# A change to a kernel

A Trainium2 kernel in Tile. Each change is traced through the code before it is run; then its result is given, and at the end why.

## The inputs

From the reference program:

~~~python
kernel_name = 'mk_adaln_d1_jaxref_r2_e56152'
_drawn_inputs = setup_inputs
def setup_inputs(seed: int=0):
    np.random.seed(seed)
    _w = jnp.asarray
    def _L0_attn_setup():
        import jax, jax.numpy as jnp
        import numpy as np
        EPS = 1e-12
        key = jax.random.key(seed)
        k1, k2 = jax.random.split(key)
        b, n, d = (4, 2048, 512)
        x = jax.random.normal(k1, (b, n, d), dtype=jnp.float32)
        W_qkva = jax.random.normal(k2, (3 * d, d), dtype=jnp.float32) * 0.02
        gamma = jnp.ones((d,), dtype=jnp.float32)
        return {'x': x, 'W_qkva': W_qkva, 'gamma': gamma}
    _L0_attn_in = _L0_attn_setup()
    def _L0_ffn_setup():
        import jax, jax.numpy as jnp
        import numpy as np
        BLOCK = 16
        _GRID = jnp.array([0.0, 0.5, 1.0, 1.5, 2.0, 3.0, 4.0, 6.0], dtype=jnp.float32)
        _MID = jnp.array([0.25, 0.75, 1.25, 1.75, 2.5, 3.5, 5.0], dtype=jnp.float32)
        def fp4_quant_dequant(x):
            shape = x.shape
            xb = x.reshape(shape[:-1] + (shape[-1] // BLOCK, BLOCK))
            scale = jnp.max(jnp.abs(xb), axis=-1, keepdims=True) / 6.0
            scale = jnp.maximum(scale, jnp.float32(1e-12))
            xn = xb / scale
            idx = jnp.searchsorted(_MID, jnp.abs(xn))
            q = _GRID[idx] * jnp.sign(xn) * scale
            return q.reshape(shape)
        def fp4_linear(x, w):
            xq = fp4_quant_dequant(x)
            wq = fp4_quant_dequant(w)
            return jnp.einsum('bsk,nk->bsn', xq, wq)
        key = jax.random.key(seed)
        k1, k2, k3, k4 = jax.random.split(key, 4)
        H, I = (512, 1408)
        x = jax.random.normal(k1, (4, 2048, H), dtype=jnp.float32)
        w_gate = jax.random.normal(k2, (I, H), dtype=jnp.float32) * 0.02
        w_up = jax.random.normal(k3, (I, H), dtype=jnp.float32) * 0.02
        w_down = jax.random.normal(k4, (H, I), dtype=jnp.float32) * 0.02
        return {'x': x, 'w_gate': w_gate, 'w_up': w_up, 'w_down': w_down}
    _L0_ffn_in = _L0_ffn_setup()
    _L0_c = _w((lambda *s: np.random.randn(*s).astype(np.float32) * 0.05)(2, 512))
    _L0_wmod = _w((lambda *s: np.random.randn(*s).astype(np.float32) * 0.05)(512, 6 * 512) * 512 ** (-0.5))
    _d = {'L0_attn_x': _L0_attn_in['x'], 'L0_attn_W_qkva': _L0_attn_in['W_qkva'], 'L0_attn_gamma': _L0_attn_in['gamma'], 'L0_ffn_w_gate': _L0_ffn_in['w_gate'], 'L0_ffn_w_up': _L0_ffn_in['w_up'], 'L0_ffn_w_down': _L0_ffn_in['w_down'], 'L0_c': _L0_c, 'L0_wmod': _L0_wmod}
    _x0 = _d['L0_attn_x']
    _d['L0_attn_x'] = jax.random.normal(jax.random.fold_in(jax.random.key(seed), 1), (2, 4096, 512), dtype=_x0.dtype)
    del _x0
    return _d
def setup_inputs(seed=0):
    import zlib
    import numpy as np
    out = dict(_drawn_inputs(seed))
    spreads = {'L0_attn_gamma': (1.0, 0.6)}
    factors = {'L0_ffn_w_gate': 2.689}
    for name, (base, spread) in spreads.items():
        noise = np.random.default_rng([zlib.crc32(name.encode()), seed]).standard_normal(out[name].shape)
        drawn = base * np.exp(spread * noise) if base else spread * noise
        out[name] = jnp.asarray(drawn.astype(out[name].dtype))
    for name, factor in factors.items():
        out[name] = (out[name] * factor).astype(out[name].dtype)
    return out
~~~

## The kernel

This version passes the check below. Parts that the changes do not touch are left out, as marked.

~~~python
from contextlib import ExitStack
import concourse.bass as bass
import concourse.tile as tile
from concourse import mybir
from concourse._compat import with_exitstack
F32 = mybir.dt.float32
F16 = mybir.dt.float16
BF16 = mybir.dt.bfloat16
U16 = mybir.dt.uint16
AF = mybir.ActivationFunctionType
ALU = mybir.AluOpType
AX = mybir.AxisListType
PSUM = bass.MemoryType.PSUM
DRAM = bass.MemoryType.DRAM
P = 128
D = 512
KC = D // P
B = 2
N = 4096
INTER = 1408
IC = INTER // P
QB = 16
NBX = D // QB
NBH = INTER // QB
TB = 512
BPB = N // TB
NBLK = B * BPB
NT = B * N // P
CHUNKS = [(0, 512), (512, 1024), (1024, 1408)]
WIDE = [(j, n1 - n0) for j, (n0, n1) in enumerate(CHUNKS)]
TIE = 1.0 + 3.0 * 2.0**-23
UNTIE = 1.0 - 3.0 * 2.0**-23
MAGIC = 2.0**22
FLOOR = 1.25 * MAGIC
WPEAK = 2.0**11
XGAIN = 2.0**8
# ... lines 37 to 49 left out
):
    nc = tc.nc
    V, A, G, T, S = nc.vector, nc.scalar, nc.gpsimd, nc.tensor, nc.sync
    const = ctx.enter_context(tc.tile_pool(name="const", bufs=1))
    work = ctx.enter_context(tc.tile_pool(name="work", bufs=2))
    small = ctx.enter_context(tc.tile_pool(name="small", bufs=3))
    dram = ctx.enter_context(tc.tile_pool(name="dram", bufs=1, space=DRAM))
    psm = ctx.enter_context(tc.tile_pool(name="psm", bufs=1, space=PSUM))
    pst = ctx.enter_context(tc.tile_pool(name="pst", bufs=2, space=PSUM))
    modd = [dram.tile([B, D], F32, name=f"modd_{s}") for s in range(6)]
    def ctile(shape, dtype, name, tag=None):
        return const.tile(shape, dtype, name=name, tag=tag or name)
    def bank(j, shape=(P, TB)):
        return psm.tile(list(shape), F32, name="mm", tag=f"mm{j}")
    def side(shape):
        return pst.tile(list(shape), F32, name="sd", tag="sd")
    mhalf = ctile([P, 4], F32, "mhalf")
    V.memset(mhalf, -0.5)
    phalf = ctile([P, 4], F32, "phalf")
# ... lines 69 to 71 left out
    def blocks(ap):
        return ap.rearrange("p (b k) -> p b k", k=QB)
    def spread(ap, nb):
        return ap.unsqueeze(2).to_broadcast([P, nb, QB])
    def flat(ap):
        return ap.rearrange("p a d -> p (a d)")
    ring = None
    def quant(src, sb, rt, nb, hl, late=False):
        inv = small.tile([P, nb], F32, name="inv", tag=f"inv{nb}", bufs=2)
        V.reciprocal(inv, sb)
        sh = small.tile([P, nb], BF16, name="sh", tag=f"sh{nb}", bufs=2)
        A.activation(sh, sb, AF.Copy, scale=rt)
        yield
        pool, w = (ring, INTER) if nb == NBH else (work, D)
        xn = pool.tile([P, w], F32, name="xn", tag=f"xn{w}", bufs=1)[:, : nb * QB]
        V.tensor_tensor(blocks(xn), blocks(src), spread(inv, nb), ALU.mult)
        sl = small.tile([P, nb], F32, name="sl", tag=f"sl{nb}", bufs=2)
# ... lines 89 to 91 left out
        she = pool.tile([P, w], BF16, name="she", tag=f"she{w}", bufs=1)[:, : nb * QB]
# ... lines 93 to 96 left out
        A.activation(a, xn, AF.Abs, scale=MAGIC)
        if late:
            A.activation(blocks(she), spread(sh, nb), AF.Copy, scale=WPEAK)
        sle = pool.tile([P, w], F16, name="sle", tag=f"sle{w}", bufs=1)[:, : nb * QB]
        A.activation(blocks(sle), spread(sl, nb), AF.Copy, scale=WPEAK)
        yield
        V.scalar_tensor_tensor(out=xn, in0=a, scalar=FLOOR, in1=xn, op0=ALU.max, op1=ALU.add)
        yield
        nq = hl[:, 0, :]
        V.scalar_tensor_tensor(out=nq, in0=a, scalar=FLOOR, in1=xn, op0=ALU.max, op1=ALU.subtract)
# ... lines 107 to 110 left out
    def run(steps):
        for _ in steps:
            pass
    def act_scales(am, nb, gain, ncol, got):
        sb = small.tile([P, nb], F32, name="sb", tag=f"sb{nb}", bufs=2)
        V.tensor_scalar(sb, am, 6e-12, TIE / 6.0, ALU.max, ALU.mult)
        rms = small.tile([P, 1], F32, name="rms", tag=f"rms{nb}")
        V.tensor_reduce(rms, sb, AX.X, ALU.max)
        rt = small.tile([P, 1], F32, name="rt", tag=f"rt{nb}")
        V.reciprocal(rt, rms)
        u = small.tile([P, ncol], F32, name="u", tag=f"u{nb}", bufs=5)
        A.activation(u, gain, AF.Copy, scale=rms)
        got += [sb, rt, u]
    def block_max(am, src):
        V.tensor_reduce(
            am, src.rearrange("p (b k) -> p b k", k=QB), AX.X, ALU.max, apply_absolute_value=True
        )
    def moments(xt):
        st = small.tile([P, 6], F32, name="st", tag="st")
        V.bn_stats(st, xt)
        return st
    def mean_rstd(st):
        mv = small.tile([P, 2], F32, name="mv", tag="mv", bufs=5)
        V.bn_aggr(mv, st)
        rstd = small.tile([P, 1], F32, name="rstd", tag="rstd", bufs=5)
        G.tensor_scalar(rstd, mv[:, 1:2], 1e-5, None, ALU.add)
        G.tensor_tensor(rstd, rstd, mhalf[:, 0:1], ALU.pow)
        return mv[:, 0:1], rstd
    def center(xt, mean, scale):
        h = load_tile()
        V.scalar_tensor_tensor(
            out=h, in0=xt, scalar=mean, in1=scale, op0=ALU.subtract, op1=ALU.mult
        )
        return h
    def shift(h, rstd, by):
        V.scalar_tensor_tensor(out=h, in0=h, scalar=rstd, in1=by, op0=ALU.mult, op1=ALU.add)
    def new_hl():
        return work.tile([P, 2, D], F16, name="hl", tag="hl", bufs=4)
    def load_tile():
        return work.tile([P, D], F32, name="ld", tag="ld", bufs=6)
    pa = ExitStack()
    apool = pa.enter_context(tc.tile_pool(name="apool", bufs=1))
    def atile(shape, dtype, name, bufs=1):
        return apool.tile(shape, dtype, name=name, tag=name, bufs=bufs)
    scratch = [ctile([P, INTER * KC], F32, f"scratch{j}", tag=f"weights{j}") for j in range(3)]
    def piece(j, n, w):
        return scratch[j][:, n * D : (n + w) * D]
    wm = {}
    for s, (j, n) in {1: (0, 0), 0: (0, KC), 2: (1, 0), 3: (1, KC), 4: (0, 0), 5: (0, KC)}.items():
        wm[s] = piece(j, n, KC).rearrange("p (k e) -> p k e", k=KC)
    wq = {divmod(n, 3): piece(2, n, 1) if n < 11 else piece(1, 2 * KC, 1) for n in range(12)}
    cT = atile([P, KC, B], F32, "cT")
    sc = atile([P, KC, B], F32, "sc")
    with nc.allow_non_contiguous_dma(reason="c is 4 KB"):
        for b in range(B):
            S.dma_start(cT[:, :, b], c[b].rearrange("(k p) -> p k", p=P))
    warm = atile([P, 4], F32, "warm")
    A.activation(warm, mhalf, AF.Sigmoid)
    A.activation(sc, cT, AF.Sigmoid)
    V.tensor_mul(sc, sc, cT)
    def load_part(e, part):
        S.dma_start(wq[e, part], w_qkva[part * D + e * P : part * D + (e + 1) * P, :])
    def load_mod(s, pieces=1):
        w = KC // pieces
        for k in range(0, KC, w):
            S.dma_start(
                wm[s][:, k : k + w, :],
                wmod[k * P : (k + w) * P, s * D : (s + 1) * D].rearrange("(k p) e -> p k e", p=P),
            )
    def mod_spread(s, b):
        pm = side((P, D))
        for k in range(KC):
            T.matmul(
                pm,
                sc[:, k, b : b + 1].to_broadcast([P, P]),
                wm[s][:, k, :],
                start=k == 0,
                stop=k == KC - 1,
            )
        return pm
    def mod_rows(s):
        pm = side((P, D))
        for k in range(KC):
            T.matmul(pm[:B, :], sc[:, k, :], wm[s][:, k, :], start=k == 0, stop=k == KC - 1)
        return s, pm[:B, :]
    def mod_columns(s):
        pm = side((P, KC, B))
        for e in range(KC):
            for k in range(KC):
                T.matmul(
                    pm[:, e, :],
                    wm[s][:, k, e * P : (e + 1) * P],
                    sc[:, k, :],
                    start=k == 0,
                    stop=k == KC - 1,
                )
        return pm
    def signed_floor(dst, src, mag):
        A.activation(mag, src, AF.Abs)
        V.tensor_scalar(dst, src, 0.0, 2.0, ALU.is_ge, ALU.mult)
        V.tensor_scalar(mag, mag, 0.25, None, ALU.max)
        V.scalar_tensor_tensor(
            out=dst, in0=dst, scalar=1.0, in1=mag, op0=ALU.subtract, op1=ALU.mult
        )
    def mod_store(s, pm, tag="row"):
        row = apool.tile([B, D], F32, name="row", tag=tag, bufs=1)
        if s == 5:
            signed_floor(row, pm, apool.tile([B, D], F32, name="mag", tag="y", bufs=3))
        else:
            A.activation(row, pm, AF.Copy, bias=1.0 if s in (1, 4) else 0.0)
        G.dma_start(modd[s], row)
    def mod_load(s, b, tag):
        t = ctile([P, D], F32, f"mod{s}_{b}", tag=tag)
        S.dma_start(t, modd[s][b : b + 1, :].to_broadcast([P, D]))
        return t
    gam = ctile([P, D], F32, "gam", tag="mod_gb")
    wqT = atile([P, 2 * KC, 3 * D], F16, "wqT")
    us = atile([P, KC, 3], F32, "us")
    rs = atile([P, KC, 3], F32, "rs")
    gq = atile([P, KC, B], F32, "gq")
    def load_qkva(e):
        for part in (2, 1, 0):
            load_part(e, part)
    def gamma_qkva(e, part, engine=G):
        engine.tensor_tensor(wq[e, part], wq[e, part], gam, ALU.mult)
    def square_qkva(e, part):
        sq = work.tile([P, D], BF16, name="sq", tag="sq", bufs=1)
        A.activation(sq, wq[e, part], AF.Square, accum_out=us[:, e, part : part + 1])
    def inverse_qkva(e, a=0, b=3):
        V.tensor_scalar(rs[:, e, a:b], us[:, e, a:b], 1e-36, 2.0**-28, ALU.max, ALU.mult)
        G.tensor_tensor(rs[:, e, a:b], rs[:, e, a:b], mhalf[:, : b - a], ALU.pow)
    def scale_qkva(e):
        inverse_qkva(e)
        gain_qkva(e)
    def gain_qkva(e):
        V.tensor_scalar(
            us[:, e, :], us[:, e, :], 1e-36, 2.0**-28 / (XGAIN * XGAIN), ALU.max, ALU.mult
        )
        G.tensor_tensor(us[:, e, :], us[:, e, :], phalf[:, :3], ALU.pow)
    whl = {}
    def hi_qkva(e, part, on_act):
        w = wq[e, part]
        hl = whl[e, part] = new_hl()
        rsc = rs[:, e, part : part + 1]
        if on_act:
            A.activation(hl[:, 0, :], w, AF.Copy, scale=rsc)
        else:
            V.tensor_scalar(hl[:, 0, :], w, rsc, None, ALU.mult)
    def lo_qkva(e, part):
        w = wq[e, part]
        hl = whl.pop((e, part))
        r = part * KC + e
        V.scalar_tensor_tensor(
            out=hl[:, 1, :],
            in0=w,
            scalar=rs[:, e, part : part + 1],
            in1=hl[:, 0, :],
            op0=ALU.mult,
            op1=ALU.subtract,
        )
        S.dma_start_transpose(wqT[:, :, r * P : (r + 1) * P], flat(hl))
    PARTS = (2, 1, 0)
    xld, xstat, xh, xrows = {}, {}, {}, {}
    def norm_load(g):
        i, t = divmod(g, KC)
        if i not in xrows:
            xrows[i] = apool.tile([P, KC, D], F32, name="xr", tag="xr", bufs=4)
        xld[g] = xrows[i][:, t, :]
        b, t0 = divmod(g * P, N)
        S.dma_start(xld[g], x[b, t0 : t0 + P, :])
    def norm_moments(g):
        xstat[g] = moments(xld[g])
    def norm_stats(g):
        xstat[g] = mean_rstd(xstat[g])
    def norm_center(g):
        xh[g] = center(xld.pop(g), xstat[g][0], ca[g * P // N])
    def norm_shift(g):
        shift(xh[g], xstat.pop(g)[1], sa[g * P // N])
    def norm_square(g):
        h = xh[g]
        sq = work.tile([P, D], BF16, name="sq", tag="sq", bufs=1)
        ss = small.tile([P, 1], F32, name="ss", tag="ss")
        A.activation(sq, h, AF.Square, accum_out=ss)
        xh[g] = h, ss
    def norm_gain(g, engine=V):
        h, ss = xh[g]
        engine.tensor_scalar(ss, ss, 1e-24, 1.0 / (D * XGAIN * XGAIN), ALU.max, ALU.mult)
        rn = small.tile([P, 1], F32, name="rn", tag="rn")
        G.tensor_tensor(rn, ss, mhalf[:, 0:1], ALU.pow)
        xh[g] = h, rn
    def norm_hi(g):
        h, rn = xh[g]
        hl = new_hl()
        A.activation(hl[:, 0, :], h, AF.Copy, scale=rn)
        xh[g] = h, rn, hl
    def norm_lo(g, xT):
        h, rn, hl = xh.pop(g)
        V.scalar_tensor_tensor(
            out=hl[:, 1, :], in0=h, scalar=rn, in1=hl[:, 0, :], op0=ALU.mult, op1=ALU.subtract
        )
        t = g % KC
        S.dma_start_transpose(xT[:, :, t * P : (t + 1) * P], flat(hl))
    def new_xT():
        return apool.tile([P, 2 * KC, TB], F16, name="xT", tag="xT", bufs=2)
    carry = [None] * KC
    PASSES = [(0, 0), (0, 1), (1, 0)]
    def mix(i, xT, e):
        ps = [bank(3 * (e % 2) + j) for j in range(3)]
        width = P if i == 0 and e == 0 else TB
        for t in range(0, TB, width):
            for pp, part in zip(ps, PARTS):
                r = part * KC + e
                n = 0
                for k in range(KC):
                    for wp, xp in PASSES:
                        T.matmul(
                            pp[:, t : t + width],
                            wqT[:, wp * KC + k, r * P : (r + 1) * P],
                            xT[:, xp * KC + k, t : t + width],
                            start=n == 0,
                            stop=n == 3 * KC - 1,
                        )
                        n += 1
        return i, e, ps
    def gates(i, e, ps):
        sig = apool.tile([P, TB], F32, name="sig", tag="sig", bufs=1)
        A.activation(sig, ps[0], AF.Sigmoid, scale=us[:, e, 2:3])
        return i, e, ps, sig
    def scan(i, e, ps, sig):
        y = apool.tile([P, TB], F32, name="y", tag="y", bufs=3)
        init = 0.0 if i % BPB == 0 else carry[e]
        V.tensor_tensor_scan(out=y, data0=sig, data1=ps[1], initial=init, op0=ALU.mult, op1=ALU.add)
        if i % BPB != BPB - 1:
            cy = small.tile([P, 1], F32, name="cy", tag="cy", bufs=8)
            A.copy(cy, y[:, TB - 1 : TB])
            carry[e] = cy
        return i, e, ps, y
    def read_out(i, e, ps, y):
        b = i // BPB
        V.scalar_tensor_tensor(
            out=y, in0=ps[2], scalar=gq[:, e, b : b + 1], in1=y, op0=ALU.mult, op1=ALU.mult
        )
        return i, e, y
    def halves(i, e, y):
        yh = apool.tile([P, 2, TB], U16, name="yh", tag="yh", bufs=1)
        A.copy(yh, y.bitcast(U16).rearrange("p (t h) -> p h t", h=2))
        yt = apool.tile([P, 2, KC, P], U16, name="yt", tag="yt", bufs=2)
        S.dma_start_transpose(
            yt.rearrange("p h t e -> p (h t) e"), yh.rearrange("p h t -> p (h t)")
        )
        return i, e, y, yt
    def joined(i, e, y, yt):
        A.copy(
            y.bitcast(U16).rearrange("p (t e h) -> p t e h", t=KC, h=2),
            yt.rearrange("p h t e -> p t e h"),
        )
        return i, e, y
    def residual(i, e, y):
        xs = xrows[i][:, :, e * P : (e + 1) * P]
        G.tensor_tensor(xs, xs, y.rearrange("p (t e) -> p t e", t=KC), ALU.add)
        b, t0 = divmod(i * TB, N)
        G.dma_start(
            out[b, t0 : t0 + TB, e * P : (e + 1) * P].rearrange("(t p) d -> p t d", p=P), xs
        )
# ... lines 375 to 379 left out
    def load_rows(w, i):
        wt = load_tile()
        S.dma_start(wt, w[i * P : (i + 1) * P, :])
        return wt
    def load_down(i, j):
        n0, n1 = CHUNKS[j]
        wt = load_tile()[:, : n1 - n0]
        S.dma_start(wt, w_down[i * P : (i + 1) * P, n0:n1])
        return wt
    def weight_max(wt, am, col, first):
        block_max(am, wt)
        V.tensor_scalar(am, am, 6e-12, TIE / 6.0, ALU.max, ALU.mult)
        if first:
            V.tensor_reduce(gsum[:, col : col + 1], am, AX.X, ALU.max)
        else:
            m = small.tile([P, 1], F32, name="gm", tag="gm")
            V.tensor_reduce(m, am, AX.X, ALU.max)
            V.tensor_tensor(gsum[:, col : col + 1], gsum[:, col : col + 1], m, ALU.max)
    gmax = dram.tile([P, 3], F32, name="gmax")
    peaks = []
    def collect_max():
        G.dma_start(gmax, gsum)
    def spread_max():
        gall = apool.tile([P, P, 3], F32, name="gall", tag="row", bufs=1)
        G.dma_start(gall, gmax.unsqueeze(0).to_broadcast([P, P, 3]))
        peaks.append(gall)
    def finish_max():
        gs = small.tile([P, 3], F32, name="gs", tag="gs", bufs=1)
        V.tensor_reduce(gs, peaks.pop().rearrange("p q c -> p c q"), AX.X, ALU.max)
        V.reciprocal(rwk, gs)
        un = UNTIE * UNTIE / (WPEAK * WPEAK)
        V.tensor_scalar(ugu, gs[:, 0:2], un, None, ALU.mult)
        V.tensor_scalar(ud, gs[:, 2:3], un, None, ALU.mult)
    wts = {}
    def weights(name, j, shape):
        if name not in wts:
            wts[name] = ctile(shape, F16, name, tag=f"weights{j}")
        return wts[name]
    def quant_rows(wt, i, am, col):
        dst = weights(("wgT", "wuT")[col], col, [P, 2 * KC, INTER])
        hl = new_hl()
        yield from quant(wt, am, rwk[:, col : col + 1], NBX, hl, late=True)
        S.dma_start_transpose(dst[:, :, i * P : (i + 1) * P], flat(hl))
    def wd_chunk(wp, k):
        j = k * P // 512
        n0, n1 = CHUNKS[j]
        return 2 * (n0 // P) + wp * ((n1 - n0) // P) + k - n0 // P
# ... lines 427 to 430 left out
        hl = new_hl().rearrange("p a d -> p (a d)")[:, : 2 * w]
# ... lines 432 to 455 left out
    def load_units(items):
        got = []
        for kind, arg in items:
            if kind in ("max", "rows"):
                got.append((kind, arg, load_rows(arg[2], arg[0])))
            elif kind in ("maxd", "down"):
                got.append((kind, arg, load_down(*arg)))
            else:
                got.append((kind, arg, None))
        return got
    def prep_gain(e):
        for part in (0, 1):
            V.tensor_tensor(
                gq[:, e, :], gq[:, e, :], us[:, e, part : part + 1].to_broadcast([P, B]), ALU.mult
            )
    qx, x1s, xst, gbs = {}, {}, {}, {}
    mods = {}
    def mods_for(b):
        if b not in mods:
            mods[b] = (mod_load(4, b, f"mod_c{b}"), mod_load(3, b, f"mod_s{b}"))
        return mods[b]
    def load_x1(i):
        x1 = load_tile()
        b, t0 = divmod(i * P, N)
        S.dma_start(x1, out[b, t0 : t0 + P, :])
        return x1
    def stats_x(x1):
        sq = work.tile([P, D], BF16, name="sq", tag="sq", bufs=1)
        nm = small.tile([P, 1], F32, name="nm", tag="nm", bufs=5)
        A.activation(sq, x1, AF.Copy, scale=-1.0 / D, accum_out=nm)
        sq = work.tile([P, D], BF16, name="sq", tag="sq", bufs=1)
        ss = small.tile([P, 1], F32, name="vs", tag="vs")
        A.activation(sq, x1, AF.Square, bias=nm, accum_out=ss)
        rstd = small.tile([P, 1], F32, name="rstd", tag="rstd", bufs=5)
        G.tensor_scalar(rstd, ss, 1.0 / D, 1e-5, ALU.mult, ALU.add)
        G.tensor_tensor(rstd, rstd, mhalf[:, 0:1], ALU.pow)
        return nm, rstd
    def quant_x(i, x1, st):
        scale, by = mods_for(i * P // N)
        nm, rstd = st
        h = x1
        V.scalar_tensor_tensor(out=h, in0=h, scalar=nm, in1=scale, op0=ALU.add, op1=ALU.mult)
# ... lines 498 to 500 left out
        am = small.tile([P, NBX], F32, name="amx", tag="amx")
        block_max(am, h)
        yield
        got = []
        act_scales(am, NBX, ugu, 2, got)
        sb, rt, u = got
        hl = new_hl()
        yield from quant(h, sb, rt, NBX, hl)
        x2T = work.tile([P, 2 * KC, P], F16, name="x2T", tag="x2T", bufs=3)
        S.dma_start_transpose(x2T, flat(hl))
        qx[i] = x2T, u
    class Unit:
        def __init__(self, kind, arg, wt):
            self.kind, self.arg, self.wt = kind, arg, wt
            self.step = 0
            if kind == "rows":
                i, col, _, ams = arg
                self.gen = quant_rows(wt, i, ams[i], col)
            elif kind == "down":
                self.gen = quant_down(wt, *arg)
        def advance(self, pos):
            if self.kind in ("rows", "down"):
                if pos == self.step:
                    next(self.gen, None)
                    self.step += 1
            elif pos == 3:
                if self.kind == "max":
                    i, col, _, ams = self.arg
                    weight_max(self.wt, ams[i], col, i == 0)
                elif self.kind == "maxd":
                    i, j = self.arg
                    weight_max(self.wt, am_d[i][j], 2, self.arg == (0, 0))
                elif self.kind == "collect":
                    collect_max()
                elif self.kind == "spread":
                    spread_max()
                else:
                    finish_max()
                self.step = 7
    ca = [ctile([P, D], F32, "ca0", tag="mod_c0"), None]
    sa = [ctile([P, D], F32, "sa0", tag="mod_s0"), None]
    def start():
        a, b_, c_ = PARTS
        def load_mod_piece(s, k):
            S.dma_start(wm[s][:, k, :], wmod[k * P : (k + 1) * P, s * D : (s + 1) * D])
        load_mod(1, KC)
        norm_load(0)
        S.dma_start(gam, gamma.partition_broadcast(P))
        for k, then in enumerate((PARTS[0], PARTS[1], PARTS[2], None)):
            if then is None:
                norm_load(1)
            else:
                load_part(0, then)
            load_mod_piece(0, k)
        norm_load(2)
        norm_load(3)
        load_qkva(1)
        norm_load(KC)
        pc = mod_spread(1, 0)
        ps = mod_spread(0, 0)
        r1 = mod_rows(1)
        r0 = mod_rows(0)
        norm_moments(0)
        norm_stats(0)
        gamma_qkva(0, a, V)
        A.activation(ca[0], pc, AF.Copy, bias=1.0)
        square_qkva(0, a)
        gamma_qkva(0, b_, V)
        square_qkva(0, b_)
        inverse_qkva(0, a, a + 1)
        norm_center(0)
        gamma_qkva(0, c_, V)
        inverse_qkva(0, b_, b_ + 1)
        hi_qkva(0, a, True)
        square_qkva(0, c_)
        lo_qkva(0, a)
        inverse_qkva(0, c_, c_ + 1)
        hi_qkva(0, b_, True)
        norm_moments(1)
        norm_stats(1)
        lo_qkva(0, b_)
        A.copy(sa[0], ps)
        norm_center(1)
        hi_qkva(0, c_, True)
        norm_shift(0)
        norm_square(0)
        lo_qkva(0, c_)
        norm_gain(0, G)
        norm_shift(1)
        norm_square(1)
        norm_hi(0)
        norm_moments(2)
        norm_moments(3)
        norm_gain(1, G)
        norm_stats(2)
        norm_hi(1)
        norm_stats(3)
        norm_lo(0, xT)
        norm_center(2)
        norm_shift(2)
        norm_square(2)
        norm_lo(1, xT)
        load_mod(2)
        norm_gain(2, G)
        norm_center(3)
        norm_shift(3)
        norm_square(3)
        norm_gain(3, G)
        norm_hi(2)
        gamma_qkva(1, a, V)
        norm_lo(2, xT)
        norm_hi(3)
        gamma_qkva(1, b_, V)
        square_qkva(1, a)
        square_qkva(1, b_)
        norm_lo(3, xT)
        load_qkva(2)
        norm_load(KC + 1)
        inverse_qkva(1, b_, a + 1)
        gamma_qkva(1, c_, V)
        mod_store(*r1, tag="yh")
        square_qkva(1, c_)
        mod_store(*r0)
        hi_qkva(1, a, False)
        inverse_qkva(1, c_, c_ + 1)
        for part in PARTS:
            gamma_qkva(2, part)
        lo_qkva(1, a)
        hi_qkva(1, b_, True)
        norm_moments(KC)
        hi_qkva(1, c_, True)
        lo_qkva(1, b_)
        norm_stats(KC)
        lo_qkva(1, c_)
        norm_load(KC + 2)
        load_qkva(3)
        norm_center(KC)
        for part in PARTS:
            square_qkva(2, part)
        norm_shift(KC)
        norm_square(KC)
        norm_gain(KC, G)
        gain_qkva(0)
        norm_moments(KC + 1)
        inverse_qkva(2)
        norm_stats(KC + 1)
        for part in PARTS:
            hi_qkva(2, part, False)
            lo_qkva(2, part)
        gain_qkva(1)
        gain_qkva(2)
    units, coming = [], []
    gate = rows = None
    joining = []
    NS = NBLK * KC
    MODS = {8: 3, 11: 4, 14: 5}
    plan = [[]] * (KC + 1) + plan
    order = tc.manual_schedule(engines={V.engine, A.engine, G.engine, S.engine, T.engine})
    with order:
        xT = new_xT()
        start()
        for slot in range(NS + 3):
            i, e = divmod(slot, KC)
            if e == 0 and slot < NS:
                if slot:
                    xT = nxT
                nxT = new_xT() if i + 1 < NBLK else None
            units, coming = coming, load_units(plan[slot]) if slot < len(plan) else []
            g = slot + KC
            if g + 3 < NT:
                norm_load(g + 3)
            cur = mix(i, xT, e) if slot < NS else None
            late = rows
            rows = None
            if slot == 0:
                cols = mod_columns(2)
            elif slot in MODS:
                rows = mod_rows(MODS[slot])
            if gate is not None:
                gate = gates(*gate)
            if len(joining) == 2 or slot >= NS + 2:
                residual(*joined(*joining.pop(0)))
            if g < NT:
                norm_hi(g)
            if gate is not None:
                gate = scan(*gate)
            if slot == 1:
                signed_floor(gq, cols, atile([P, KC, B], F32, "mag"))
                prep_gain(0)
            if g + 2 < NT:
                norm_moments(g + 2)
            if gate is not None:
                gate = read_out(*gate)
            if g < NT:
                norm_lo(g, nxT)
            if gate is not None:
                joining.append(halves(*gate))
            if slot == 1:
                for part in PARTS:
                    square_qkva(3, part)
            if g + 2 < NT:
                norm_stats(g + 2)
            for u in units:
                u.advance(1)
# ... lines 705 to 709 left out
            if g + 1 < NT:
                norm_shift(g + 1)
                norm_square(g + 1)
            if slot == 1:
                scale_qkva(3)
                for part in PARTS:
                    hi_qkva(3, part, False)
                    lo_qkva(3, part)
            for u in units:
                u.advance(4)
            coming = [Unit(*c_) for c_ in coming]
            for u in coming:
                u.advance(0)
            if g + 1 < NT:
                norm_gain(g + 1, G)
            if slot == 0:
                for part in PARTS:
                    gamma_qkva(3, part)
            for u in units:
                u.advance(5)
                u.advance(6)
            assert all(u.step == 7 for u in units)
            if 0 < slot < KC:
                prep_gain(slot)
            if slot + 2 in MODS:
                load_mod(MODS[slot + 2])
            if late is not None:
                mod_store(*late)
            if slot == KC + 1:
                ca[1] = mod_load(1, 1, "mod_c1")
                sa[1] = mod_load(0, 1, "mod_s1")
            if slot == NS // 2 + KC:
                mods_for(0)
            if slot == NS // 2 + KC + 2:
                gbs[0] = mod_load(5, 0, "mod_gb")
            if slot in (NS - 6, NS - 5):
                for n in range(2):
                    n += 2 * (slot - NS + 6)
                    x1s[n] = load_x1(n)
            if NS - 5 <= slot < NS - 1:
                n = slot - NS + 5
                xst[n] = stats_x(x1s[n])
                if n in (1, 2):
# ... lines 753 to 757 left out
    ring = ctx.enter_context(tc.tile_pool(name="ring", bufs=2))
    def products(i):
# ... lines 760 to 778 left out
        return pairs, u, ring.tile([P, INTER], F32, name="hid", tag="hid", bufs=2)
    def silu(j, pairs, u, hid):
        w = CHUNKS[j][1] - CHUNKS[j][0]
        sl = ring.tile([P, 512], F32, name="silu", tag="silu")
        A.activation(sl[:, :w], pairs[j][0][:, :w], AF.Silu, scale=u[:, 0:1])
        return sl
    def gated(j, sl, pairs, u, hid):
        n0, n1 = CHUNKS[j]
        V.scalar_tensor_tensor(
            out=hid[:, n0:n1],
            in0=pairs[j][1][:, : n1 - n0],
            scalar=u[:, 1:2],
            in1=sl[:, : n1 - n0],
            op0=ALU.mult,
            op1=ALU.mult,
        )
    def quant_h(i, hid):
        am = small.tile([P, NBH], F32, name="amh", tag="amh")
        block_max(am, hid)
        got = []
        act_scales(am, NBH, ud, 1, got)
        sb, rt, u = got
        hl = ring.tile([P, 2, INTER], F16, name="hhl", tag="hhl", bufs=2)
        yield from quant(hid, sb, rt, NBH, hl)
        hT = ring.tile([P, 2 * IC, P], F16, name="hT", tag="hT", bufs=3)
        S.dma_start_transpose(hT, flat(hl))
        qh[i] = hT, u
# ... lines 806 to 820 left out
    def finish(i, pd, u):
        b, t0 = divmod(i * P, N)
        if b not in gbs:
            t = ring.tile([P, D], F32, name="mod_gb1", tag="mod_gb1", bufs=1)
            S.dma_start(t, modd[5][b : b + 1, :].to_broadcast([P, D]))
            gbs[b] = t
        o = ring.tile([P, D], F32, name="o", tag="o", bufs=3)
        def scaled(d):
            V.scalar_tensor_tensor(
                out=o[:, d], in0=pd[:, d], scalar=u, in1=gbs[b][:, d], op0=ALU.mult, op1=ALU.mult
            )
        if i < NT - 1:
# ... lines 833 to 839 left out
            S.dma_start(out[b, t0 : t0 + P, d], o[:, d])
    LAG, LEAD = 2, 2
    qh = {}
    def step(gen, n=1):
        for _ in range(n):
            if gen is not None:
                next(gen, None)
    with tc.manual_schedule(engines={V.engine, A.engine, G.engine, S.engine, T.engine}):
        h = None
        ended = []
        for i in range(NT):
            last = i == NT - 1
            work_i = products(i)
            downs = [] if i == NT - 2 else [i - LAG - 1, i - LAG] if last else [i - LAG]
            ending, ended = ended, [down(d) for d in downs if d >= 0]
            x = None
            if i + LEAD < NT:
                x = quant_x(i + LEAD, x1s.pop(i + LEAD), xst.pop(i + LEAD))
            if i + LEAD + 2 < NT:
                x1s[i + LEAD + 2] = load_x1(i + LEAD + 2)
            step(x, 2)
            step(h)
            step(h)
            step(h, 2)
            sl = silu(0, *work_i)
            step(x)
            if i + LEAD + 1 < NT and i > 0:
                xst[i + LEAD + 1] = stats_x(x1s[i + LEAD + 1])
            step(x)
            gated(0, sl, *work_i)
            step(x)
            sl = silu(1, *work_i)
            step(x)
# ... lines 873 to 884 left out
        finish(*ended.pop(0))
        ended.append(down(NT - 1))
        for e in ended:
            finish(*e)
_TC = dict(schedule_with_timeline_sim=True)
_INS = [
# ... lines 891 to 899 left out
_OUTS = [((B, N, D), "float32")]
def kernel(**inputs):
    import numpy as _np
    import concourse.bacc as _bacc
    import concourse.tile as _tile
    from concourse import mybir as _mybir
    from concourse.bass_utils import run_bass_kernel_spmd as _run
    nc = _bacc.Bacc("TRN2", target_bir_lowering=False, num_devices=1)
    arrays, args = {}, []
    for name in _INS:
        a = _np.ascontiguousarray(inputs[name])
        arrays[f"in_{name}_dram"] = a
        args.append(
            nc.dram_tensor(
# ... lines 914 to 916 left out
    for i, (shape, dtype) in enumerate(_OUTS):
        dt = _mybir.dt.from_np(_np.dtype(dtype))
        args.append(nc.dram_tensor(f"out_{i}_dram", shape, dt, kind="ExternalOutput").ap())
    with _tile.TileContext(nc, **_TC) as tc:
        tile_adaln_block(tc, *args)
    r = _run(nc, [arrays], core_ids=[0])
    got = tuple(r.results[0][f"out_{i}_dram"] for i in range(len(_OUTS)))
    return got[0]
~~~

## The check

Each version is built for the chip and then run in the instruction-level simulator with its race detector on. The run must end, and the outputs must be finite and agree with the reference within bounds. A version can fail by a data race, a semaphore race, a deadlock, NaN or inf, wrong values, a read of memory that it has not written, or a refusal by the build. The simulator fills memory that was never written with NaN and refuses most reads of bytes that still belong to an earlier tile. Tile gives a tile its slot at its first write; tiles of one tag take their slots in the order in which the code first writes them, while other ready work may be reordered; a deadlock over slots is found when the kernel is built. The race detector takes semaphore waits and drains, with what follows from them, as order. Queue order serves between TensorE's matmuls and transposes, except in the row-tile case below; on another engine it does not order a compute instruction's write after an earlier compute instruction's read, whatever the distance. It also counts as data races, when nothing orders them, two engines on one PSUM bank and 32-partition quadrant, reads included; two matmuls from different row tiles of one tiling mode into one bank and quadrant; and two Pool instructions in which different Q7 cores both read or both write the same 16 partitions, the cores being counted from each operand's start partition. A wait on an engine's compute instruction covers its earlier compute instructions. Most reads of SBUF or PSUM bytes last written under another tensor's name are refused, padding included.

## Change 1, to the kernel above

~~~diff
--- before.py
+++ after.py
@@ -3,6 +3,7 @@
 import concourse.tile as tile
 from concourse import mybir
 from concourse._compat import with_exitstack
+from concourse.masks import make_identity
 F32 = mybir.dt.float32
 F16 = mybir.dt.float16
 BF16 = mybir.dt.bfloat16
@@ -158,9 +159,21 @@
     wm = {}
     for s, (j, n) in {1: (0, 0), 0: (0, KC), 2: (1, 0), 3: (1, KC), 4: (0, 0), 5: (0, KC)}.items():
         wm[s] = piece(j, n, KC).rearrange("p (k e) -> p k e", k=KC)
-    wq = {divmod(n, 3): piece(2, n, 1) if n < 11 else piece(1, 2 * KC, 1) for n in range(12)}
+    def group(e):
+        j, n = (2, 3 * e) if e < 3 else (1, 2 * KC)
+        return piece(j, n, 3).rearrange("p (k f) -> p k f", k=KC)
+    wq = [group(e) for e in range(KC)]
+    spare = scratch[2].bitcast(BF16)[:, 18 * D : 22 * D]
+    wsq = spare[:, : KC * 3 * P].rearrange("p (k f) -> p k f", k=KC)
+    diag = spare[:, KC * 3 * P : (KC + 1) * 3 * P].rearrange("p (a f) -> p a f", a=3)
     cT = atile([P, KC, B], F32, "cT")
     sc = atile([P, KC, B], F32, "sc")
+    gT = atile([P, KC], F32, "gT")
+    ident = atile([P, P], BF16, "ident")
+    ones = atile([P, P], BF16, "ones")
+    make_identity(nc, ident)
+    V.tensor_scalar(ident, ident, 1.0 / XGAIN, None, ALU.mult)
+    V.memset(ones, 1.0)
     with nc.allow_non_contiguous_dma(reason="c is 4 KB"):
         for b in range(B):
             S.dma_start(cT[:, :, b], c[b].rearrange("(k p) -> p k", p=P))
@@ -168,8 +181,6 @@
     A.activation(warm, mhalf, AF.Sigmoid)
     A.activation(sc, cT, AF.Sigmoid)
     V.tensor_mul(sc, sc, cT)
-    def load_part(e, part):
-        S.dma_start(wq[e, part], w_qkva[part * D + e * P : part * D + (e + 1) * P, :])
     def load_mod(s, pieces=1):
         w = KC // pieces
         for k in range(0, KC, w):
@@ -223,52 +234,54 @@
         t = ctile([P, D], F32, f"mod{s}_{b}", tag=tag)
         S.dma_start(t, modd[s][b : b + 1, :].to_broadcast([P, D]))
         return t
-    gam = ctile([P, D], F32, "gam", tag="mod_gb")
-    wqT = atile([P, 2 * KC, 3 * D], F16, "wqT")
+    wqT = [atile([P, 2, KC, 3, P], F16, f"wqT{e}") for e in range(KC)]
     us = atile([P, KC, 3], F32, "us")
-    rs = atile([P, KC, 3], F32, "rs")
+    rs = atile([P, KC, 3], BF16, "rs")
     gq = atile([P, KC, B], F32, "gq")
     def load_qkva(e):
-        for part in (2, 1, 0):
-            load_part(e, part)
-    def gamma_qkva(e, part, engine=G):
-        engine.tensor_tensor(wq[e, part], wq[e, part], gam, ALU.mult)
-    def square_qkva(e, part):
-        sq = work.tile([P, D], BF16, name="sq", tag="sq", bufs=1)
-        A.activation(sq, wq[e, part], AF.Square, accum_out=us[:, e, part : part + 1])
-    def inverse_qkva(e, a=0, b=3):
-        V.tensor_scalar(rs[:, e, a:b], us[:, e, a:b], 1e-36, 2.0**-28, ALU.max, ALU.mult)
-        G.tensor_tensor(rs[:, e, a:b], rs[:, e, a:b], mhalf[:, : b - a], ALU.pow)
-    def scale_qkva(e):
-        inverse_qkva(e)
-        gain_qkva(e)
-    def gain_qkva(e):
+        for k in range(0, KC, 2):
+            S.dma_start(wq[e][:, k : k + 2], w_qkva[e][:, k : k + 2])
+    def square_qkva(e, k):
+        A.activation(wsq[:, k, :], wq[e][:, k, :], AF.Square, scale=gT[:, k : k + 1])
+    def sum_qkva(e, ps):
+        for part in range(3):
+            for k in range(KC):
+                T.matmul(
+                    ps[:, part : part + 1],
+                    wsq[:, k, part * P : (part + 1) * P],
+                    ones[:, :1],
+                    start=k == 0,
+                    stop=k == KC - 1,
+                )
+        return ps
+    def inverse_qkva(e, ps):
         V.tensor_scalar(
-            us[:, e, :], us[:, e, :], 1e-36, 2.0**-28 / (XGAIN * XGAIN), ALU.max, ALU.mult
-        )
-        G.tensor_tensor(us[:, e, :], us[:, e, :], phalf[:, :3], ALU.pow)
-    whl = {}
-    def hi_qkva(e, part, on_act):
-        w = wq[e, part]
-        hl = whl[e, part] = new_hl()
-        rsc = rs[:, e, part : part + 1]
-        if on_act:
-            A.activation(hl[:, 0, :], w, AF.Copy, scale=rsc)
-        else:
-            V.tensor_scalar(hl[:, 0, :], w, rsc, None, ALU.mult)
-    def lo_qkva(e, part):
-        w = wq[e, part]
-        hl = whl.pop((e, part))
-        r = part * KC + e
+            us[:, e, :], ps, 1e-36, 2.0**-28 / (XGAIN * XGAIN), ALU.max, ALU.mult
+        )
+        G.tensor_tensor(rs[:, e, :], us[:, e, :], mhalf[:, :3], ALU.pow)
+        V.tensor_tensor(
+            diag,
+            ident.unsqueeze(1).to_broadcast([P, 3, P]),
+            rs[:, e, :].unsqueeze(2).to_broadcast([P, 3, P]),
+            ALU.mult,
+        )
+        V.reciprocal(us[:, e, :], rs[:, e, :])
+    def spread_qkva(e, ps):
+        T.matmul(ps, ones, diag.rearrange("p a f -> p (a f)"), start=True, stop=True)
+        return ps
+    def scale_qkva(e, k, ps):
+        w = wq[e][:, k, :]
         V.scalar_tensor_tensor(
-            out=hl[:, 1, :],
-            in0=w,
-            scalar=rs[:, e, part : part + 1],
-            in1=hl[:, 0, :],
-            op0=ALU.mult,
-            op1=ALU.subtract,
-        )
-        S.dma_start_transpose(wqT[:, :, r * P : (r + 1) * P], flat(hl))
+            out=w, in0=w, scalar=gT[:, k : k + 1], in1=ps, op0=ALU.mult, op1=ALU.mult
+        )
+    def parts_qkva(e, k):
+        return (wqT[e][:, n, k : k + 2].rearrange("p k a f -> p k (a f)") for n in range(2))
+    def hi_qkva(e, k):
+        hi, _ = parts_qkva(e, k)
+        A.copy(hi, wq[e][:, k : k + 2, :])
+    def lo_qkva(e, k):
+        hi, lo = parts_qkva(e, k)
+        V.tensor_tensor(lo, wq[e][:, k : k + 2, :], hi, ALU.subtract)
     PARTS = (2, 1, 0)
     xld, xstat, xh, xrows = {}, {}, {}, {}
     def norm_load(g):
@@ -284,8 +297,8 @@
         xstat[g] = mean_rstd(xstat[g])
     def norm_center(g):
         xh[g] = center(xld.pop(g), xstat[g][0], ca[g * P // N])
-    def norm_shift(g):
-        shift(xh[g], xstat.pop(g)[1], sa[g * P // N])
+    def norm_shift(g, by=None):
+        shift(xh[g], xstat.pop(g)[1], sa[g * P // N] if by is None else by)
     def norm_square(g):
         h = xh[g]
         sq = work.tile([P, D], BF16, name="sq", tag="sq", bufs=1)
@@ -314,24 +327,24 @@
         return apool.tile([P, 2 * KC, TB], F16, name="xT", tag="xT", bufs=2)
     carry = [None] * KC
     PASSES = [(0, 0), (0, 1), (1, 0)]
-    def mix(i, xT, e):
+    def mix(i, xT, e, got):
         ps = [bank(3 * (e % 2) + j) for j in range(3)]
+        got.append((i, e, ps))
         width = P if i == 0 and e == 0 else TB
         for t in range(0, TB, width):
             for pp, part in zip(ps, PARTS):
-                r = part * KC + e
                 n = 0
                 for k in range(KC):
                     for wp, xp in PASSES:
                         T.matmul(
                             pp[:, t : t + width],
-                            wqT[:, wp * KC + k, r * P : (r + 1) * P],
+                            wqT[e][:, wp, k, part, :],
                             xT[:, xp * KC + k, t : t + width],
                             start=n == 0,
                             stop=n == 3 * KC - 1,
                         )
                         n += 1
-        return i, e, ps
+                yield
     def gates(i, e, ps):
         sig = apool.tile([P, TB], F32, name="sig", tag="sig", bufs=1)
         A.activation(sig, ps[0], AF.Sigmoid, scale=us[:, e, 2:3])
@@ -539,116 +552,109 @@
                 self.step = 7
     ca = [ctile([P, D], F32, "ca0", tag="mod_c0"), None]
     sa = [ctile([P, D], F32, "sa0", tag="mod_s0"), None]
-    def start():
-        a, b_, c_ = PARTS
+    def start(first):
         def load_mod_piece(s, k):
             S.dma_start(wm[s][:, k, :], wmod[k * P : (k + 1) * P, s * D : (s + 1) * D])
+        S.dma_start(gT, gamma.rearrange("(k p) -> p k", p=P))
+        load_qkva(0)
+        norm_load(0)
         load_mod(1, KC)
-        norm_load(0)
-        S.dma_start(gam, gamma.partition_broadcast(P))
-        for k, then in enumerate((PARTS[0], PARTS[1], PARTS[2], None)):
-            if then is None:
-                norm_load(1)
-            else:
-                load_part(0, then)
-            load_mod_piece(0, k)
+        load_mod(0, KC)
+        norm_load(1)
         norm_load(2)
         norm_load(3)
         load_qkva(1)
-        norm_load(KC)
+        for k in range(KC):
+            square_qkva(0, k)
+        w0 = sum_qkva(0, bank(3)[:, :3])
         pc = mod_spread(1, 0)
+        inverse_qkva(0, w0)
+        b0 = spread_qkva(0, bank(4)[:, : 3 * P])
         ps = mod_spread(0, 0)
         r1 = mod_rows(1)
         r0 = mod_rows(0)
         norm_moments(0)
         norm_stats(0)
-        gamma_qkva(0, a, V)
         A.activation(ca[0], pc, AF.Copy, bias=1.0)
-        square_qkva(0, a)
-        gamma_qkva(0, b_, V)
-        square_qkva(0, b_)
-        inverse_qkva(0, a, a + 1)
+        for k in range(0, KC, 2):
+            scale_qkva(0, k, b0)
+            scale_qkva(0, k + 1, b0)
+            hi_qkva(0, k)
         norm_center(0)
-        gamma_qkva(0, c_, V)
-        inverse_qkva(0, b_, b_ + 1)
-        hi_qkva(0, a, True)
-        square_qkva(0, c_)
-        lo_qkva(0, a)
-        inverse_qkva(0, c_, c_ + 1)
-        hi_qkva(0, b_, True)
+        for k in range(0, KC, 2):
+            lo_qkva(0, k)
+        norm_shift(0, ps)
+        A.copy(sa[0], ps)
+        norm_square(0)
+        norm_gain(0, G)
         norm_moments(1)
         norm_stats(1)
-        lo_qkva(0, b_)
-        A.copy(sa[0], ps)
         norm_center(1)
-        hi_qkva(0, c_, True)
-        norm_shift(0)
-        norm_square(0)
-        lo_qkva(0, c_)
-        norm_gain(0, G)
+        norm_hi(0)
         norm_shift(1)
         norm_square(1)
-        norm_hi(0)
+        norm_gain(1, G)
         norm_moments(2)
-        norm_moments(3)
-        norm_gain(1, G)
         norm_stats(2)
+        norm_lo(0, xT)
+        load_qkva(2)
+        step(first, 3)
         norm_hi(1)
-        norm_stats(3)
-        norm_lo(0, xT)
+        for k in range(KC):
+            square_qkva(1, k)
         norm_center(2)
+        norm_lo(1, xT)
+        w1 = sum_qkva(1, bank(5)[:, :3])
+        step(first, 3)
         norm_shift(2)
         norm_square(2)
-        norm_lo(1, xT)
-        load_mod(2)
         norm_gain(2, G)
+        load_mod_piece(2, 0)
+        load_mod_piece(2, 1)
+        norm_moments(3)
+        norm_stats(3)
+        norm_hi(2)
         norm_center(3)
+        inverse_qkva(1, w1)
+        b1 = spread_qkva(1, bank(3)[:, : 3 * P])
+        norm_lo(2, xT)
+        load_mod_piece(2, 2)
+        load_mod_piece(2, 3)
+        step(first, 3)
         norm_shift(3)
         norm_square(3)
         norm_gain(3, G)
-        norm_hi(2)
-        gamma_qkva(1, a, V)
-        norm_lo(2, xT)
+        mod_store(*r1, tag="yh")
         norm_hi(3)
-        gamma_qkva(1, b_, V)
-        square_qkva(1, a)
-        square_qkva(1, b_)
+        mod_store(*r0)
+        for k in range(0, KC, 2):
+            scale_qkva(1, k, b1)
+            scale_qkva(1, k + 1, b1)
+            hi_qkva(1, k)
         norm_lo(3, xT)
-        load_qkva(2)
+        norm_load(KC)
+        load_qkva(3)
         norm_load(KC + 1)
-        inverse_qkva(1, b_, a + 1)
-        gamma_qkva(1, c_, V)
-        mod_store(*r1, tag="yh")
-        square_qkva(1, c_)
-        mod_store(*r0)
-        hi_qkva(1, a, False)
-        inverse_qkva(1, c_, c_ + 1)
-        for part in PARTS:
-            gamma_qkva(2, part)
-        lo_qkva(1, a)
-        hi_qkva(1, b_, True)
+        norm_load(KC + 2)
+        step(first, 3)
+        for k in range(KC):
+            square_qkva(2, k)
+        w2 = sum_qkva(2, side((P, 3)))
+        for k in range(0, KC, 2):
+            lo_qkva(1, k)
         norm_moments(KC)
-        hi_qkva(1, c_, True)
-        lo_qkva(1, b_)
         norm_stats(KC)
-        lo_qkva(1, c_)
-        norm_load(KC + 2)
-        load_qkva(3)
+        inverse_qkva(2, w2)
         norm_center(KC)
-        for part in PARTS:
-            square_qkva(2, part)
         norm_shift(KC)
         norm_square(KC)
         norm_gain(KC, G)
-        gain_qkva(0)
         norm_moments(KC + 1)
-        inverse_qkva(2)
         norm_stats(KC + 1)
-        for part in PARTS:
-            hi_qkva(2, part, False)
-            lo_qkva(2, part)
-        gain_qkva(1)
-        gain_qkva(2)
+    def step(gen, n=1):
+        for _ in range(n):
+            if gen is not None:
+                next(gen, None)
     units, coming = [], []
     gate = rows = None
     joining = []
@@ -658,7 +664,6 @@
     order = tc.manual_schedule(engines={V.engine, A.engine, G.engine, S.engine, T.engine})
     with order:
         xT = new_xT()
-        start()
         for slot in range(NS + 3):
             i, e = divmod(slot, KC)
             if e == 0 and slot < NS:
@@ -669,7 +674,16 @@
             g = slot + KC
             if g + 3 < NT:
                 norm_load(g + 3)
-            cur = mix(i, xT, e) if slot < NS else None
+            got = []
+            turns = mix(i, xT, e, got) if slot < NS else None
+            if slot == 0:
+                start(turns)
+            elif slot == 1:
+                spread_ps = spread_qkva(2, side((P, 3 * P)))
+                step(turns, 2)
+            else:
+                step(turns, 3)
+            cur = got[0] if slot < NS else None
             late = rows
             rows = None
             if slot == 0:
@@ -682,6 +696,11 @@
                 residual(*joined(*joining.pop(0)))
             if g < NT:
                 norm_hi(g)
+            if slot == 1:
+                for k in range(KC):
+                    square_qkva(3, k)
+                sum_ps = sum_qkva(3, side((P, 3)))
+                step(turns)
             if gate is not None:
                 gate = scan(*gate)
             if slot == 1:
@@ -695,9 +714,6 @@
                 norm_lo(g, nxT)
             if gate is not None:
                 joining.append(halves(*gate))
-            if slot == 1:
-                for part in PARTS:
-                    square_qkva(3, part)
             if g + 2 < NT:
                 norm_stats(g + 2)
             for u in units:
@@ -710,11 +726,16 @@
             if g + 1 < NT:
                 norm_shift(g + 1)
                 norm_square(g + 1)
-            if slot == 1:
-                scale_qkva(3)
-                for part in PARTS:
-                    hi_qkva(3, part, False)
-                    lo_qkva(3, part)
+            if slot in (1, 2):
+                for k in range(0, KC, 2):
+                    scale_qkva(slot + 1, k, spread_ps)
+                    scale_qkva(slot + 1, k + 1, spread_ps)
+                    hi_qkva(slot + 1, k)
+                for k in range(0, KC, 2):
+                    lo_qkva(slot + 1, k)
+                if slot == 1:
+                    inverse_qkva(3, sum_ps)
+                    spread_ps = spread_qkva(3, side((P, 3 * P)))
             for u in units:
                 u.advance(4)
             coming = [Unit(*c_) for c_ in coming]
@@ -722,9 +743,6 @@
                 u.advance(0)
             if g + 1 < NT:
                 norm_gain(g + 1, G)
-            if slot == 0:
-                for part in PARTS:
-                    gamma_qkva(3, part)
             for u in units:
                 u.advance(5)
                 u.advance(6)
@@ -840,10 +858,6 @@
             S.dma_start(out[b, t0 : t0 + P, d], o[:, d])
     LAG, LEAD = 2, 2
     qh = {}
-    def step(gen, n=1):
-        for _ in range(n):
-            if gen is not None:
-                next(gen, None)
     with tc.manual_schedule(engines={V.engine, A.engine, G.engine, S.engine, T.engine}):
         h = None
         ended = []
@@ -907,7 +921,10 @@
     nc = _bacc.Bacc("TRN2", target_bir_lowering=False, num_devices=1)
     arrays, args = {}, []
     for name in _INS:
-        a = _np.ascontiguousarray(inputs[name])
+        a = _np.asarray(inputs[name])
+        if name == "L0_attn_W_qkva":
+            a = a.reshape(3, KC, P, KC, P).transpose(1, 4, 3, 0, 2).reshape(KC, P, KC, 3 * P)
+        a = _np.ascontiguousarray(a)
         arrays[f"in_{name}_dram"] = a
         args.append(
             nc.dram_tensor(
~~~

### Trace

1. Hunks in order.
 - Import of `make_identity`.
 - `wq` becomes four regions of `scratch[2]` and `scratch[1]`; `wsq` and `diag` take the tail of `scratch[2]`; new `gT`, `ident`, `ones`.
 - `load_part` goes. `wqT` becomes four tiles, `rs` becomes BF16, `gam` goes, and the qkva helpers are rewritten around PE sums and spreads.
 - `norm_shift` gains `by`.
 - `mix` becomes a generator with `got`.
 - `start(first)` is reordered and uses banks mm3, mm4, mm5 and the tag `sd`.
 - `step` moves up; the slot loop calls `start` in slot 0 and handles groups 2 and 3 in slots 1 and 2.
 - The host rearranges `L0_attn_W_qkva`.

2. Do the scratch regions overlap? A scratch tile is 5632 fp32, or 11·512. Groups 0, 1, 2 take 0:1536, 1536:3072, 3072:4608 of `scratch[2]`. `spare` is BF16 elements 9216:11264, which is fp32 4608:5632. `wsq` takes 1536 of its 2048 elements and `diag` 384, ending at 1920. Group 3 is `piece(1, 8, 3)`, fp32 4096:5632 of `scratch[1]`; `wm[2]` and `wm[3]` end at 4096. All disjoint, and all under the scratch tiles' own names.

3. Host layout. The reshape gives (part, e, r, k, c); `transpose(1, 4, 3, 0, 2)` gives (e, c, k, part, r). So `w_qkva[e]` is [128, 4, 384], with partition c holding input feature k·128+c. `gT` is `"(k p) -> p k"`, the same feature. The stationary operand `wqT[e][:, wp, k, part, :]` has contraction on c and output r, and `xT[:, xp*KC+k]` holds feature block k. Whether the dram tensor takes its shape from `a` lies in left-out lines of `kernel`.

4. Scaling values. `us` is ss·2^-28/2^16; `rs` is its power -0.5, rounded to BF16, or 2^22/sqrt(ss). `diag` is `ident` (1/256, exact) times `rs`; a power of two keeps the BF16 value exact. Ones-times-diag spreads 2^14/sqrt(ss) to every partition. Then `V.reciprocal(us, rs)` inverts the rounded value, so weight scale times `us` is 2^-8, as the old pair gave. BF16 error in the sum therefore cancels. Values match.

5. Operand legality. The squares use an fp32 [P,1] scale. `sum_qkva` multiplies BF16 by BF16 into one fp32 column. Three groups share a bank but run one after another, each closed before the next `start`; the Trainium skill's PSUM page says that the start clears bits, not data, so finished columns stay. `scale_qkva` has one PSUM tensor input, `in1=ps`, within that page's limit of one. `G.tensor_tensor` in `inverse_qkva` reads `us` and `mhalf`, both SBUF. The hi and lo writes are [P,2,384] to SBUF. 384 fp32 is 1536 bytes, within a bank.

6. Is the new DMA of `gT` acceptable to the builder? `S.dma_start(gT, gamma.rearrange("(k p) -> p k", p=P))` has a source last dim stepping 128 elements, and it stands outside `with nc.allow_non_contiguous_dma`, which wraps the similar loads of `cT`. The Trainium skill's DMA page says that a strided last dim lowers to one descriptor per element: 512 of them here, slow but legal. Whether the builder refuses it without the wrapper cannot be read from the printed lines. This remains an open risk.

7. The generator in slot 0. Width 128 gives four t trips times three parts, 12 yields; `start` calls `step(first, 3)` four times, 12. The trip for t=0 follows `norm_lo(0, xT)`, t=128 follows `norm_lo(1)`, t=256 `norm_lo(2)`, t=384 `norm_lo(3)`. `wqT[0]` is complete before the first. In slot 1 there are three yields: two, then one after `sum_qkva(3)`. From slot 2 on, three at once. `got[0]` is filled on the first `next`. At slot 64 and beyond `turns` is None, `step` skips it, and `cur` is None.

8. Weights before use. `wqT[1]` is finished by `lo_qkva(1, k)` inside `start`; slot 1 reads it. Group 2 is scaled and split in slot 1, read in slot 2. Group 3 is done in slot 2 and read in slot 3. `us` of group 3 is set in slot 1 and first read by `prep_gain(3)` in slot 3. Each precedes its reader.

9. Banks. mm3 holds w0, then b1; w0 ends with `inverse_qkva(0, w0)`. mm4 holds b0, mm5 holds w1. Slot 1's mix takes mm3..5 after `scale_qkva(1)` and `inverse_qkva(1)`, all earlier on V. Slot 0's mix uses mm0..2.

10. Tag `sd`, two slots, first-write order: pc, ps, r1, r0, w2, cols, spread 2, sum 3, spread 3. r1 waits for the `ca[0]` activation. r0 waits for the readers of ps: `norm_shift(0, ps)` on V and `A.copy(sa[0], ps)`. Those V and A instructions need only b0, which PE issues before ps. w2 waits for `mod_store(*r1)`, cols for `mod_store(*r0)`, spread 2 for `inverse_qkva(2, w2)`.

11. Does sum 3 deadlock? PE in slot 1 issues it before the code reaches `signed_floor(gq, cols, ...)`, whose reads release cols. Ahead of that on A stand `gates` for slot 0, `norm_hi(5)`, the four squares of group 3 and `A.copy(cy)`; on V, `scan` for slot 0. They need PE's slot 0 and `sum_qkva(2)`, both already issued, and nothing after sum 3. PE waits, then proceeds; no cycle. Spread 3 waits for `scale_qkva(2)`, which needs spread 2 only.

12. Reuse of `wsq` and `diag`. The squares for e+1 overwrite `wsq` after PE's `sum_qkva(e)`; `inverse_qkva(e+1)` overwrites `diag` after `spread_qkva(e)`. Every such pair is issued with the reader first, and Tile places the semaphores. `norm_shift(0, ps)` and `A.copy(sa[0], ps)` share one PSUM bank on two engines; Tile orders same-bank pairs of one tensor.

13. Load order. Slot 0 now issues `norm_load(7)` before `start`, so `xrows[1]` is written before `xrows[0]`. Four `xr` slots exist. Even if `xrows[4]` (slot 9) had to follow `xrows[1]`, whose last residual comes in slot 10, slot 10's `joined` needs a transpose already queued in slot 8 and PE work on blocks already transposed. It would be a delay, not a cycle. `start` loads 0 to 6, and slot 1 loads 8; none is missed.

14. Space. `wqT` stays at 4·6144 = 24576 bytes. `ident` and `ones` add 256 each and `gT` 16, while `rs` halves: growth is about half a KiB. `gam` used the tag `mod_gb`, which `gbs[0]` keeps. The total cannot be formed, since some tiles are in left-out lines.

15. New helpers' first reads: `ones` by memset, `ident` by `make_identity` and then the in-place multiply, `gT` by DMA before the first square. `step` is defined before the loop that calls `start`. The removed waits go with removed tiles.

16. Weighing. No race, slot cycle, unwritten read or value error was found. The riskiest access is sum 3's wait on cols, closed by `signed_floor(gq, cols, ...)` depending on nothing later on PE. The remaining doubts are the builder's treatment of the `gT` load, the space total and whether the dram tensor takes its shape from `a`. The forecast is a pass, with a refusal by the build as the main alternative.

Verdict before the run: it passes the check (chance of passing: 71 in 100).

### Result

The version passed the check.

## Why change 1 passed

A near version read memory that it had not written, or went out of bounds:

~~~text
RuntimeError: Attempt to read data for sbuf tensor scratch2_89 (id: 12) accessed memory that's uninitialized
~~~

From that version to this one:

~~~diff
--- before.py
+++ after.py
@@ -565,13 +565,13 @@
         norm_load(3)
         load_qkva(1)
+        for k in range(KC):
+            square_qkva(0, k)
         w0 = sum_qkva(0, bank(3)[:, :3])
         pc = mod_spread(1, 0)
+        inverse_qkva(0, w0)
         b0 = spread_qkva(0, bank(4)[:, : 3 * P])
         ps = mod_spread(0, 0)
         r1 = mod_rows(1)
         r0 = mod_rows(0)
-        for k in range(KC):
-            square_qkva(0, k)
-        inverse_qkva(0, w0)
         norm_moments(0)
         norm_stats(0)
~~~

The easiest break is the first use of the tail of `scratch[2]`. `wsq` and `diag` are views of it that no DMA fills: their only writers are `square_qkva` (ScalarE) and the tensor_tensor in `inverse_qkva` (VectorE). Dependencies are tracked from the accesses in the order the code writes them, so a matmul traced before its producer gets no wait on it.

In this version `start` writes `square_qkva(0, k)` for all four k before `w0 = sum_qkva(0, bank(3)[:, :3])`, and `inverse_qkva(0, w0)` before `b0 = spread_qkva(0, bank(4)[:, : 3 * P])`. Both PE reads thus follow their writers.

The near version put both producers after `mod_rows(0)`, behind both readers. Its message names `scratch2_89` as "uninitialized". That is the tile under both views; the message does not name the instruction. The likely first reader is `sum_qkva(0, ...)` on `wsq`, since it precedes the spread on PE; the read of `diag` had the same fault. The check's statement and the message give the rule for a plain matmul's operands, as here: a read of memory the version has not written fails. Groups 1 to 3 keep the order square, sum, inverse, spread. Later squares overwrite `wsq` only after the earlier `sum_qkva`.

On a chip. No chip run of this version is shown, and a pass in the simulator leaves that open.

The trace in hindsight. The forecast was right. No single step decided it, and the place where the near version broke was only half checked: step 12 tests the later overwrites of `wsq` and `diag`, and step 15 lists the first writers of `ones`, `ident` and `gT`, but neither names the first writers of those two views.

Step 10, "need only b0", is false: `norm_center(0)`, ahead of `norm_shift(0, ps)`, reads `ca[0]`, copied from pc, and the shift reads ps itself. PE issues w0, pc, b0 and ps before r1, so no cycle follows.

Step 11, "which needs spread 2 only", is false: `scale_qkva(2, ...)` also reads `wq[2]` and `gT`.

The pass settles the open doubts on the `gT` load, the space total and the dram shape in left-out lines of `kernel`.

To carry over. When a setup sequence is reordered around scratch views that only compute instructions fill, check for each view that its first writer is issued before its first reader, as well as that later overwrites follow earlier reads.
